# Rebalancing the attention mask tiles between the Scalar and Vector engines, with a deeper relu ring and a new SBUF layout for the ring and the masks

A Trainium2 kernel in raw Bass, reviewed for correctness before it was run.

## The reference

~~~python
import numpy as np
import jax
import jax.numpy as jnp
def _softmax(x, axis=-1):
    return jax.nn.softmax(x, axis=axis)
def _gelu(x):
    return jax.nn.gelu(x, approximate=True)
def _silu(x):
    return jax.nn.silu(x)
def _sigmoid(x):
    return jax.nn.sigmoid(x)
def _layernorm(x, axis=-1, eps=1e-05):
    m = jnp.mean(x, axis=axis, keepdims=True)
    v = jnp.var(x, axis=axis, keepdims=True)
    return (x - m) / jnp.sqrt(v + eps)
def _scatter_add(tgt, idx, src, axis=0):
    return tgt.at[idx].add(src)
def _segment_sum(src, seg, n):
    return jax.ops.segment_sum(src, seg, n)
kernel_name = 'mk_adj_ffn_d1_adj_r2_e5c3f9'
def setup_inputs(seed: int=0):
    np.random.seed(seed)
    _w = jnp.asarray
    def _rec_inputs():
        import jax
        import jax.numpy as jnp
        _gk = jax.random.key(seed)
        x = -0.0002928 + 1 * jax.random.normal(jax.random.fold_in(_gk, 1), (2048, 512), jnp.float32)
        _w = (1.0 + jnp.arange(2048, dtype=jnp.float32)) ** (-0.5)
        _w = _w / _w.mean()
        _pij = jnp.clip(0.0078125 * _w[:, None] * _w[None, :], 0.0, 1.0)
        _a = jax.random.uniform(jax.random.fold_in(_gk, 2), (2048, 2048)) < _pij
        _af = _a.astype(jnp.float32)
        adj = _af
        return (x, adj)
    x, adj = _rec_inputs()
    def _L0_gnn_setup():
        import jax, jax.numpy as jnp
        import numpy as np
        N = 2048
        D_IN = 512
        H = 16
        DH = D_IN // H
        ALPHA = 0.2
        MASK_VAL = -65500.0
        key = jax.random.key(seed)
        ks = jax.random.split(key, 7)
        x = jax.random.normal(ks[0], (N, D_IN), dtype=jnp.float32)
        adj = jax.random.randint(ks[1], (N, N), 0, 2).astype(jnp.float32)
        s = 1.0 / np.sqrt(D_IN)
        W_seq = jax.random.normal(ks[2], (D_IN, D_IN), dtype=jnp.float32) * s
        a1 = jax.random.normal(ks[3], (DH,), dtype=jnp.float32) / np.sqrt(DH)
        a2 = jax.random.normal(ks[4], (DH,), dtype=jnp.float32) / np.sqrt(DH)
        W_out = jax.random.normal(ks[5], (D_IN, D_IN), dtype=jnp.float32) * s
        b_out = jax.random.normal(ks[6], (D_IN,), dtype=jnp.float32) * 0.01
        return {'x': x, 'adj': adj, 'W_seq': W_seq, 'a1': a1, 'a2': a2, 'W_out': W_out, 'b_out': b_out}
    _L0_gnn_all = _L0_gnn_setup()
    _L0_gnn_in = {k: v for k, v in _L0_gnn_all.items() if k in ('W_seq', 'a1', 'a2', 'W_out', 'b_out')}
    del _L0_gnn_all
    def _L0_ffn_setup():
        import jax, jax.numpy as jnp
        import numpy as np
        NUM_EXPERTS = 8
        CAPACITY_FACTOR = 1.0
        key = jax.random.key(seed)
        k1, k2, k3, k4 = jax.random.split(key, 4)
        B, S, D, E, F = (8, 1024, 512, NUM_EXPERTS, 2048)
        x = jax.random.normal(k1, (B, S, D), dtype=jnp.float32)
        router_w = jax.random.normal(k2, (D, E), dtype=jnp.float32) * D ** (-0.5)
        w1 = jax.random.normal(k3, (E, D, F), dtype=jnp.float32) * D ** (-0.5)
        w2 = jax.random.normal(k4, (E, F, D), dtype=jnp.float32) * F ** (-0.5)
        return {'x': x, 'router_w': router_w, 'w1': w1, 'w2': w2}
    _L0_ffn_all = _L0_ffn_setup()
    _L0_ffn_in = {k: v for k, v in _L0_ffn_all.items() if k in ('router_w', 'w1', 'w2')}
    del _L0_ffn_all
    return {'x': x, 'adj': adj, 'L0_gnn_W_seq': _L0_gnn_in['W_seq'], 'L0_gnn_a1': _L0_gnn_in['a1'], 'L0_gnn_a2': _L0_gnn_in['a2'], 'L0_gnn_W_out': _L0_gnn_in['W_out'], 'L0_gnn_b_out': _L0_gnn_in['b_out'], 'L0_ffn_router_w': _L0_ffn_in['router_w'], 'L0_ffn_w1': _L0_ffn_in['w1'], 'L0_ffn_w2': _L0_ffn_in['w2']}
def reference(x, adj, L0_gnn_W_seq, L0_gnn_a1, L0_gnn_a2, L0_gnn_W_out, L0_gnn_b_out, L0_ffn_router_w, L0_ffn_w1, L0_ffn_w2):
    import jax
    import jax.numpy as jnp
    def _L0_gnn_ref(x, adj, W_seq, a1, a2, W_out, b_out):
        import jax, jax.numpy as jnp
        import numpy as np
        N = 2048
        D_IN = 512
        H = 16
        DH = D_IN // H
        ALPHA = 0.2
        MASK_VAL = -65500.0
        seq = (x @ W_seq).reshape(N, H, DH)
        score1 = jnp.einsum('nhd,d->hn', seq, a1)
        score2 = jnp.einsum('nhd,d->hn', seq, a2)
        scores = score1[:, :, None] + score2[:, None, :]
        scores = jax.nn.leaky_relu(scores, negative_slope=ALPHA)
        scores = scores + (1.0 - adj)[None, :, :] * MASK_VAL
        attn = jax.nn.softmax(scores, axis=-1)
        hidden = jnp.einsum('hij,jhd->ihd', attn, seq).reshape(N, D_IN)
        hidden = hidden @ W_out + b_out
        return jax.nn.elu(hidden)
    def _L0_ffn_ref(x, router_w, w1, w2):
        import jax, jax.numpy as jnp
        import numpy as np
        NUM_EXPERTS = 8
        CAPACITY_FACTOR = 1.0
        B, S, D = x.shape
        E = router_w.shape[1]
        T = B * S
        C = int(CAPACITY_FACTOR * T / E)
        x_flat = x.reshape(T, D)
        logits = x_flat @ router_w
        probs = jax.nn.softmax(logits, axis=-1)
        expert_idx = jnp.argmax(probs, axis=-1)
        gate = jnp.take_along_axis(probs, expert_idx[:, None], axis=1)[:, 0]
        onehot = jax.nn.one_hot(expert_idx, E, dtype=jnp.float32)
        pos_all = jnp.cumsum(onehot, axis=0) - 1.0
        pos = jnp.take_along_axis(pos_all, expert_idx[:, None], axis=1)[:, 0]
        pos = pos.astype(jnp.int32)
        keep = (pos < C).astype(x_flat.dtype)
        pos_c = jnp.clip(pos, 0, C - 1)
        expert_in = jnp.zeros((E, C, D), dtype=x_flat.dtype)
        expert_in = expert_in.at[expert_idx, pos_c].add(x_flat * keep[:, None])
        hidden = jax.nn.gelu(jnp.einsum('ecd,edf->ecf', expert_in, w1))
        expert_out = jnp.einsum('ecf,efd->ecd', hidden, w2)
        y = expert_out[expert_idx, pos_c] * (gate * keep)[:, None]
        return y.reshape(B, S, D)
    x = x + _L0_gnn_ref(_layernorm(x, axis=-1), adj, L0_gnn_W_seq, L0_gnn_a1, L0_gnn_a2, L0_gnn_W_out, L0_gnn_b_out)
    x = x + _L0_ffn_ref(_layernorm(x, axis=-1)[None], L0_ffn_router_w, L0_ffn_w1, L0_ffn_w2)[0]
    return x
_drawn_inputs = setup_inputs
def setup_inputs(seed=0):
    import zlib
    import numpy as np
    out = dict(_drawn_inputs(seed))
    spreads = {}
    factors = {'L0_gnn_b_out': 4.136}
    for name, (base, spread) in spreads.items():
        noise = np.random.default_rng([zlib.crc32(name.encode()), seed]).standard_normal(out[name].shape)
        drawn = base * np.exp(spread * noise) if base else spread * noise
        out[name] = jnp.asarray(drawn.astype(out[name].dtype))
    for name, factor in factors.items():
        out[name] = (out[name] * factor).astype(out[name].dtype)
    return out
~~~

## The kernel before

This version passed the check below.

Parts that the change does not touch are left out, as marked.

~~~python
from contextlib import ExitStack
import concourse.bass as bass
from concourse import mybir
ALU = mybir.AluOpType
ACT = mybir.ActivationFunctionType
AX = mybir.AxisListType
F32 = mybir.dt.float32
BF16 = mybir.dt.bfloat16
F16 = mybir.dt.float16
I32 = mybir.dt.int32
U8 = mybir.dt.uint8
F8 = mybir.dt.float8e4
U32 = mybir.dt.uint32
F32R = mybir.dt.float32r
P = 128
EPS = 1e-5
ALPHA = 0.2
LO = 2048.0
SHIFT = 256.0
STEEP = 2.0 ** 100
EDGE = 112.0
OFF = 4096
DVE_TILES = (2, 5, 7, 10, 12, 15)
def live(t, back, tiles):
    return not isinstance(t, int) or 0 <= t - back < tiles
def wait(eng, sem, count):
    if not isinstance(count, int) or count > 0:
        eng.wait_ge(sem, count)
class Steps:
    def __init__(self, eng, sem):
        self.eng, self.sem, self.base, self.n = eng, sem, 0, 0
    def done(self, ins):
        ins.then_inc(self.sem, 1)
        self.n += 1
        self.eng.wait_ge(self.sem, self.base + self.n)
def in_pairs(eng, tiles, first, last, body, steps=None, per=0):
    for t in range(first):
        body(t, t % 2)
    loops = (tiles - first) // 2
    if steps:
        start, steps.n, before = steps.base, 0, steps.n
        start = start + before
    with eng.Fori(0, loops) as i:
        for k in range(2):
            if steps:
                steps.base, steps.n = start + i * (2 * per) + k * per, 0
            body(i * 2 + (first + k), k)
            assert not steps or steps.n == per, (steps.n, per)
    if steps:
        steps.base, steps.n = start + loops * 2 * per, 0
    for t in range(tiles, last):
        body(t, t % 2)
def gnn_moe(nc, x, adj, W_seq, a1, a2, W_out, b_out, router_w, w1, w2, out):
    N, D = x.shape
    DH = a1.shape[0]
    H = D // DH
    E, _, F = w1.shape
    C = N // E
    T = N // P
    DK = D // P
    FT = F // P
    CT = C // P
    GP = FT // 2
    WC = 4
    FC = FT // WC
    DC = DH + 1
    VC = 2 * DC
    ROW = D + 4
    ACT_TILES = [j for j in range(T) if j not in DVE_TILES]
    NT, NM = 5, 8
    assert len(ACT_TILES) % NT == 0 and T % NM == 0
    s1T_dram = nc.dram_tensor("s1T_dram", (H, N), F32, kind="Internal").ap()
    slots_dram = nc.dram_tensor("slots_dram", (E * C, ROW), F32, kind="Internal").ap()
    with ExitStack() as ctx:
        def sem(name):
            return ctx.enter_context(nc.semaphore(name))
        CONST = 14336
        SIZE = 212608
        arena = ctx.enter_context(nc.sbuf_tensor("arena", [P, SIZE // 4], F32))
        cursor = [0]
        start_of = {}
        def at(offset, name, shape, dt):
            size = {F32: 4, F32R: 4, I32: 4, U32: 4, BF16: 2, F16: 2, U8: 1, F8: 1}[dt]
            n = size
            for s in shape[1:]:
                n *= s
            start_of[name] = offset
            cursor[0] = offset + (n + 31) // 32 * 32
            assert cursor[0] <= SIZE, (name, cursor[0])
            return nc.alloc_sbuf_tensor_at(name, shape, dt, offset=ARENA + offset)
        def after(name, shape, dt):
            return at(cursor[0], name, shape, dt)
        ARENA = 16512
        ident = at(0, "ident", [P, P], F32)
        ident_b = after("ident_b", [P, P], BF16)
        ones = after("ones", [H, P], F32)
        ones_b = after("ones_b", [P, P], BF16)
        earlier_b = after("earlier_b", [P, P], BF16)
        a_bc = after("a_bc", [P, 2, DH], F32)
        scores = after("scores", [P, T, 2 * H], F32)
        uu = after("uu", [P, H, T, 2], F32)
        uuV = after("uuV", [P, H, T, 2], F32)
        AA = after("AA", [P, H, T, 2], F32)
        neg_b = after("neg_b", [P, H, T], F32)
        steep_b = after("steep_b", [P, H, T], F32)
        steep_now = after("steep_now", [P, 2, T], F32)
        bmax = after("bmax", [P, H], F32)
        bmaxT = after("bmaxT", [H, 1], F32)
        bdiag = after("bdiag", [H, H], F32)
        B_bc = after("B_bc", [P, H], F32)
        stats = after("stats", [P, 2, 6], F32)
        mean = after("mean", [P, 2], F32)
        tile_stats = after("tile_stats", [P, T, 6], F32)
        rstd = after("rstd", [P, T], F32)
        newton = [after(f"newton{k}", [P, T], F32) for k in range(2)]
        deg = after("deg", [P, 2], F32)
        lonely = after("lonely", [P, 2], F32)
        router_sb = after("router_sb", [P, DK, E], F32)
        rden = after("rden", [P, 2, H], F32)
        logits = after("logits", [P, T, E], F32)
        rank8 = after("rank8", [P, E], F32)
        first8 = after("first8", [P, E], F32)
        rank8_i = after("rank8_i", [P, E], I32)
        first8_i = after("first8_i", [P, E], I32)
        slot_i = after("slot_i", [P, T], U32)
        assert cursor[0] <= CONST, cursor[0]
        adjT = at(CONST, "adjT", [P, T, N], U8)
        above = [after(f"above{k}", [P, N], U8) for k in range(2)]
        hid = at(CONST + T * N * 2, "hid", [P, T, H, DC], F32)
        tables = [after(f"tables{k}", [P, T, 3 * VC], F16) for k in range(2)]
        value = after("value", [P, T, VC], F32)
        both = after("both", [P, T, VC], F32)
        seq = after("seq", [P, T, D], F32)
        a_row = [after(f"a_row{k}", [P, N], F32) for k in range(2)]
        relus = [after(f"relu{k}", [P, N], F8) for k in range(NT)]
        masks = [after(f"mask{k}", [P, N], U8) for k in range(NM)]
        adj_in = [at(start_of["hid"], "adj_in0", [P, N], F32), after("adj_in1", [P, N], F32)]
        adj_b = [after(f"adj_b{k}", [P, N], BF16) for k in range(2)]
        x_in = [after(f"x_in{k}", [P, D], F32) for k in range(2)]
        xn = [after(f"xn{k}", [P, D], F32) for k in range(2)]
        assert cursor[0] <= start_of["tables0"]
        slot_init = at(start_of["tables0"], "slot_init", [P, ROW], F32)
        wseq_sb = at(start_of["a_row0"], "wseq_sb", [P, DK, D], F32)
        w_times_a = after("w_times_a", [P, 2, DK, D // 2], F32)
        xnT = [after(f"xnT{k}", [P, DK, P], F32) for k in range(2)]
        w_score = after("w_score", [P, DK, 2 * H], F32)
        assert cursor[0] <= start_of["mask0"]
        s1T = at(start_of["mask0"], "s1T", [H, N], F32)
        sumB = [after(f"sumB{k}", [P, H, T], F32) for k in range(6)]
        rows = at(CONST, "rows", [P, T, ROW], F32)
        wout_sb = after("wout_sb", [P, DK, D], F32)
        bout_bc = after("bout_bc", [P, D], F32)
        heads = [after(f"heads{k}", [P, D], F32) for k in range(2)]
        headsT = [after(f"headsT{k}", [P, DK, P], F32) for k in range(2)]
        z = [after(f"z{k}", [P, D], F32) for k in range(2)]
        xn2 = [after(f"xn2_{k}", [P, D], F32) for k in range(2)]
        xn2T = [after(f"xn2T{k}", [P, DK, P], F32) for k in range(2)]
        assert cursor[0] <= start_of["hid"], (cursor[0], start_of["hid"])
        def parts(offset, name, shape):
            raw = at(offset, f"{name}_raw", shape, F32)
            lo = at(offset, f"{name}_lo", shape, F32R)
            return raw, after(f"{name}_hi", shape, F32R), lo
        W_BASE = SIZE - 2 * WC * 2 * FC * D * 4
        w2_raw, w2_hi, w2_lo = zip(*(parts(W_BASE + c * 2 * FC * D * 4, f"w2_{c}", [P, FC, D]) for c in range(WC)))
        w1_raw, w1_hi, w1_lo = zip(*(parts(W_BASE + (WC + c) * 2 * FC * D * 4, f"w1_{c}", [P, DK, F // WC]) for c in range(WC)))
        xT_hi = [at(CONST, "xT_hi0", [P, DK, C], F32R), after("xT_hi1", [P, DK, C], F32R)]
        xT_lo = [after(f"xT_lo{k}", [P, DK, C], F32R) for k in range(2)]
        h_raw, h_hi, h_lo = parts(cursor[0], "h", [P, FT, C])
        slot_rows = [after("slot_rows0", [P, ROW], F32)]
        slot_rows += [after(f"slot_rows{k}", [P, ROW], F32) for k in range(1, 2 * CT)]
        slot_xn = [after(f"slot_xn{k}", [P, D], F32) for k in range(CT)]
        y = [after(f"y{k}", [P, D], F32) for k in range(CT)]
        assert cursor[0] <= W_BASE, (cursor[0], W_BASE)
        ez = [at(start_of["scores"], "ez0", [P, D], F32), at(start_of["uu"], "ez1", [P, D], F32)]
        rt = [at(start_of["heads0"] + 512 * k, f"rt{k}", [P, T, E], F32) for k in range(8)]
        rt1 = [at(start_of["heads0"] + 4096 + 64 * k, f"rt1_{k}", [P, T], F32) for k in range(6)]
        cum_b = at(start_of["heads0"] + 4608, "cum_b", [P, T, E], BF16)
        oh_b = at(start_of["heads0"] + 4864, "oh_b", [P, T, E], BF16)
        ps = ctx.enter_context(nc.psum_tensor("ps", [P, 8, 512], F32))
        node_ps = ps[:, :, :].rearrange("p b (i c) -> p (b i) c", i=2)
        pool_step, dve_step = sem("pool_step"), sem("dve_step")
        consts = sem("consts")
        wseq_in, a_in, slot_init_out = sem("wseq_in"), sem("a_in"), sem("slot_init_out")
        x_loaded = [sem(f"x_loaded{k}") for k in range(2)]
        adj_loaded = [sem(f"adj_loaded{k}") for k in range(2)]
        wa_products, wa_ready = sem("wa_products"), sem("wa_ready")
        xn_ready, deg_ready, adjb_ready = sem("xn_ready"), sem("deg_ready"), sem("adjb_ready")
        xn_turned, adj_turned0, adj_turned1 = sem("xn_turned"), sem("adj_turned0"), sem("adj_turned1")
        xnT_ready, adjT_half0, adjT_half1 = sem("xnT_ready"), sem("adjT_half0"), sem("adjT_half1")
        seq_product, seq_ready = sem("seq_product"), sem("seq_ready")
        s1_turned, s1T_ready, s1T_out = sem("s1_turned"), sem("s1T_ready"), sem("s1T_out")
        bmax_ready, bmax_turned = sem("bmax_ready"), sem("bmax_turned")
        bdiag_ready, bmax_spread = sem("bdiag_ready"), sem("bmax_spread")
        var_ready, dev_ready = sem("var_ready"), sem("dev_ready")
        args_ready, exps_ready, factors_ready = sem("args_ready"), sem("exps_ready"), sem("factors_ready")
        a_row_in = [sem(f"a_row_in{k}") for k in range(2)]
        relu_ready, above_ready = sem("relu_ready"), sem("above_ready")
        mask_ready, mask_used = sem("mask_ready"), sem("mask_used")
        value_ready, table_ready = sem("value_ready"), sem("table_ready")
        head_summed, lo_ready, sums_free = sem("head_summed"), sem("lo_ready"), sem("sums_free")
        head_done = sem("head_done")
        post_in, rows_in = sem("post_in"), sem("rows_in")
        heads_ready, heads_turned, headsT_ready = sem("heads_ready"), sem("heads_turned"), sem("headsT_ready")
        proj_product, z_ready, ez_ready = sem("proj_product"), sem("z_ready"), sem("ez_ready")
        xn2_ready, xn2_turned, xn2T_ready = sem("xn2_ready"), sem("xn2_turned"), sem("xn2T_ready")
        logit_product, logits_ready, x1_out = sem("logit_product"), sem("logits_ready"), sem("x1_out")
        top_gap, top_exp, onehot_ready = sem("top_gap"), sem("top_exp"), sem("onehot_ready")
        counts_ready, slots_ready, scattered = sem("counts_ready"), sem("slots_ready"), sem("scattered")
        token_number = sem("token_number")
        waited = sem("waited")
        w1_in, w2_in = ([sem(f"w{m}_in{c}") for c in range(WC)] for m in (1, 2))
        w_hi_ready, w_ready, w2_used = sem("w_hi_ready"), sem("w_ready"), sem("w2_used")
        xT_hi_ready, h_hi_ready = sem("xT_hi_ready"), sem("h_hi_ready")
        slot_in = [sem(f"slot_in{k}") for k in range(2)]
        sx_ready, sx_turned, xT_ready = sem("sx_ready"), sem("sx_turned"), sem("xT_ready")
        h_product, h_ready, y_product, y_ready = sem("h_product"), sem("h_ready"), sem("y_product"), sem("y_ready")
# ... lines 217 to 342 left out
        def _(act):
            def prepare(t, k):
                if live(t, 0, T):
                    wait(act, adj_turned1, t - 1)
                    act.wait_ge(adj_loaded[k], (t // 2 + 1) * 16 if isinstance(t, int) else (t - k) * 8 + 16)
                    act.activation(adj_b[k][:], adj_in[k][:], ACT.Copy, accum_out=deg[:, k:k + 1]).then_inc(deg_ready, 1)
                if live(t, 1, T):
                    q = 1 - k
                    act.wait_ge(xn_turned, t)
# ... lines 352 to 371 left out
            def head(h, k):
                for n, j in enumerate(ACT_TILES):
                    if n == 0:
                        act.wait_ge(a_row_in[k], (h // 2 + 1) * 16 if isinstance(h, int) else (h - k) * 8 + 16)
                        act.wait_ge(value_ready, h + 1)
                    wait_apart(act, mask_ready, (h if n >= NT else h - 1) * T + ACT_TILES[n - NT] + 1)
                    act.activation(relus[n % NT][:], a_row[k][:], ACT.Relu, scale=STEEP, bias=steep_now[:, k, j:j + 1],
                                   saturate=False).then_inc(relu_ready, 1)
                    if n == 1 and live(h, 1, H):
                        evacuate_low(h - 1)
            head(0, 0)
# ... lines 383 to 387 left out
            def post(t, k):
                if live(t, 2, T):
                    act.wait_ge(z_ready, t - 1)
                    wait(act, xn2_ready, t - 3)
                    act.activation(ez[k][:], z[k][:], ACT.Exp).then_inc(ez_ready, 1)
                if live(t, 0, T):
                    act.wait_ge(heads_turned, t + 1)
                    wait(act, proj_product, t - 1)
                    act.activation(headsT[k][:].rearrange("p a b -> p (a b)"), ps[:, k, :], ACT.Copy).then_inc(headsT_ready, 1)
                if live(t, 3, T):
                    q = 1 - k
                    act.wait_ge(xn2_turned, t - 2)
# ... lines 400 to 437 left out
        def _(dve):
# ... lines 439 to 466 left out
            def prepare(t, k):
                if live(t, 2, T):
                    dve.wait_ge(seq_product, t - 1)
                    copy(seq[:, bass.ds(t - 2, 1), :].rearrange("p o d -> p (o d)"), ps[:, 2 + k, :])
                    copy(scores[:, bass.ds(t - 2, 1), :].rearrange("p o d -> p (o d)"), ps[:, 6, 0:2 * H]).then_inc(seq_ready, 1)
                if live(t, 0, T):
                    dve.wait_ge(x_loaded[k], (t // 2 + 1) * 16 if isinstance(t, int) else (t - k) * 8 + 16)
                    wait(dve, xn_turned, t - 1)
# ... lines 475 to 477 left out
                    dve.tensor_scalar(adj_b[k][:], adj_b[k][:], lonely[:, k:k + 1], EDGE, ALU.add, ALU.mult).then_inc(adjb_ready, 1)
                if live(t, 1, T):
                    dve.wait_ge(adj_turned1, t)
                    copy(adjT[:, T // 2:T, bass.ds((t - 1) * P, P)],
                                    ps[:, 5, :].bitcast(BF16).rearrange("p (j i) -> p j i", i=P)).then_inc(adjT_half1, 1)
                if isinstance(t, int) and t == 0:
                    sum_w_times_a()
            in_pairs(dve, T, 2, T + 2, prepare, steps, 3)
            inverse_deviation(tile_stats, 1)
            dve.wait_ge(seq_ready, T)
            steps.done(dve.tensor_tensor(scores[:], scores[:], rstd[:].unsqueeze(2).broadcast_to([P, T, 2 * H]), ALU.mult))
            dve.tensor_reduce(bmax[:], scores[:, :, H:2 * H].rearrange("p t h -> p h t"), AX.X, ALU.max).then_inc(bmax_ready, 1)
            for g in range(4):
                dve.wait_ge(s1_turned, g + 1)
                dve.tensor_copy(s1T[:, g * 512:(g + 1) * 512], ps[0:H, g, :]).then_inc(s1T_ready, 1)
            dve.wait_ge(bmax_turned, 1)
            steps.done(dve.tensor_reduce(bmaxT[:], ps[0:H, 4, 0:P], AX.X, ALU.max))
            dve.tensor_scalar(bdiag[:], ident[0:H, 0:H], bmaxT[:, 0:1], None, ALU.mult).then_inc(bdiag_ready, 1)
            dve.wait_ge(bmax_spread, 1)
            steps.done(dve.tensor_copy(B_bc[:], ps[:, 5, 0:H]))
            B_all = B_bc[:].unsqueeze(2).broadcast_to([P, H, T])
            s1 = scores[:, :, 0:H].rearrange("p t h -> p h t")
            s2 = scores[:, :, H:2 * H].rearrange("p t h -> p h t")
            dve.tensor_tensor(sumB[0][:], s2, B_all, ALU.subtract).then_inc(args_ready, 1)
            steps.done(dve.tensor_tensor(sumB[1][:], s1, B_all, ALU.add))
            dve.tensor_scalar(sumB[4][:], sumB[1][:], 0.0, None, ALU.min).then_inc(args_ready, 1)
            dve.tensor_scalar(sumB[5][:], sumB[1][:], 0.0, None, ALU.max).then_inc(args_ready, 1)
            dve.tensor_scalar(neg_b[:], s2, -1.0, None, ALU.mult)
            dve.tensor_scalar(steep_b[:], s2, STEEP, None, ALU.mult).then_inc(factors_ready, 1)
            dve.wait_ge(exps_ready, 2)
            dve.tensor_scalar(uu[:, :, :, 0], sumB[2][:], SHIFT * LO, None, ALU.mult)
            steps.done(dve.tensor_scalar(uu[:, :, :, 1], sumB[3][:], -SHIFT * LO, None, ALU.mult))
            steps.done(dve.tensor_tensor(uuV[:], uu[:], rstd[:].unsqueeze(1).unsqueeze(3).broadcast_to([P, H, T, 2]), ALU.mult))
            def values(h, k):
                dve.tensor_scalar(steep_now[:, k, :], steep_b[:, bass.ds(h, 1), :].rearrange("p o t -> p (o t)"), 1.0, None, ALU.mult)
                v = value[:].rearrange("p t (b c) -> p t b c", b=2)
                u, uV = (a[:, bass.ds(h, 1), :, :].rearrange("p o t b -> p (o t) b") for a in (uu, uuV))
                dve.tensor_tensor(v[:, :, :, 0:DH], seq[:, :, bass.ds(h * DH, DH)].unsqueeze(2).broadcast_to([P, T, 2, DH]),
                                  uV.unsqueeze(3).broadcast_to([P, T, 2, DH]), ALU.mult)
                dve.tensor_copy(v[:, :, :, DH], u).then_inc(value_ready, 1)
            def split(h, k):
                dve.wait_ge(value_ready, h + 1)
                tb = tables[k]
                steps.done(dve.tensor_scalar(tb[:, :, 0:VC], value[:], 1.0 / LO, None, ALU.mult))
                steps.done(dve.scalar_tensor_tensor(out=tb[:, :, VC:2 * VC], in0=tb[:, :, 0:VC], scalar=-LO, in1=value[:],
                                                    op0=ALU.mult, op1=ALU.add))
                dve.tensor_scalar(tb[:, :, 2 * VC:3 * VC].rearrange("p t (b c) -> p t b c", b=2),
                                  tb[:, :, 0:2 * VC].rearrange("p t (b c) -> p t b c", b=2)[:, :, :, DC:VC],
                                  -1.0, None, ALU.mult).then_inc(table_ready, 1)
            def combine(h):
                for half in range(2):
                    s = slice(half * T // 2, (half + 1) * T // 2)
                    dve.wait_ge(lo_ready, h * 2 + half + 1)
                    ins = dve.tensor_tensor(both[:, s, :], node_ps[:, s, 0:VC], both[:, s, :], ALU.add).then_inc(sums_free, 1)
                dve.wait_ge(sums_free, h * 2 + 4)
                b4 = both[:].rearrange("p t (b c) -> p t b c", b=2)
                A = AA[:, bass.ds(h, 1), :, :].rearrange("p o t b -> p (o t) b").unsqueeze(3).broadcast_to([P, T, 2, DC])
                steps.done(dve.tensor_tensor(b4, b4, A, ALU.mult))
                dve.tensor_tensor(hid[:, :, bass.ds(h, 1), :].rearrange("p t o c -> p t (o c)"), b4[:, :, 0, :], b4[:, :, 1, :],
                                  ALU.add).then_inc(head_done, 1)
            dve.sem_inc(sums_free, 2)
            dve.wait_ge(slot_init_out, 16)
            values(0, 0)
            split(0, 0)
            dve.wait_ge(factors_ready, 1)
            dve.wait_ge(adjT_half0, T)
            dve.wait_ge(adjT_half1, T)
            dve.wait_ge(exps_ready, 4)
            dve.wait_ge(s1T_out, 16)
            def head(h, k):
                def compare(d):
                    j = DVE_TILES[d]
                    dve.tensor_scalar(above[d % 2][:], a_row[k][:], neg_b[:, bass.ds(h, 1), j:j + 1].rearrange("p o q -> p (o q)"),
                                      EDGE, ALU.is_gt, ALU.mult).then_inc(above_ready, 1)
                dve.wait_ge(a_row_in[k], (h // 2 + 1) * 16 if isinstance(h, int) else (h - k) * 8 + 16)
                compare(0)
                r = d = 0
                for j in range(T):
                    if j < NM:
                        wait(dve, mask_used, h * T + j + 1 - NM)
                    else:
                        dve.wait_ge(mask_used, h * T + j + 1 - NM)
                    if j in DVE_TILES:
                        dve.wait_ge(above_ready, h * len(DVE_TILES) + d + 1)
                        source, d = above[d % 2], d + 1
                    else:
                        dve.wait_ge(relu_ready, h * len(ACT_TILES) + r + 1)
                        source, r = relus[r % NT], r + 1
                    dve.tensor_tensor(masks[j % NM][:].bitcast(I32), source[:].bitcast(I32), adjT[:, j, :].bitcast(I32),
                                      ALU.bitwise_and).then_inc(mask_ready, 1)
                    if j in DVE_TILES and d < len(DVE_TILES):
                        compare(d)
                    if j == 2 and live(h, 1, H):
                        combine(h - 1)
                    if not isinstance(h, int) or h + 1 < H:
                        if j == 6:
                            values(h + 1, 1 - k)
                        if j == 12:
                            split(h + 1, 1 - k)
            head(0, 0)
            per = 3
            start = steps.base + steps.n
            with dve.Fori(0, (H - 2) // 2) as i:
                for k in range(2):
                    steps.base, steps.n = start + i * (2 * per) + k * per, 0
                    head(i * 2 + (1 + k), 1 - k)
                    assert steps.n == per
            steps.base, steps.n = start + (H - 2) * per, 0
            head(H - 1, 1)
            combine(H - 1)
            dve.wait_ge(head_done, H)
            dve.wait_ge(post_in, 32)
            dve.wait_ge(rows_in, 16 * T)
            def post(t, k):
                if live(t, 5, T):
                    q = 1 - k
                    dve.wait_ge(logit_product, t - 4)
                    copy(logits[:, bass.ds(t - 5, 1), :].rearrange("p o e -> p (o e)"), ps[:, 6 + q, 0:E]).then_inc(logits_ready, 1)
                if live(t, 0, T):
                    hd = hid[:, bass.ds(t, 1), :, :].rearrange("p o h c -> p (o h) c")
                    steps.done(dve.reciprocal(rden[:, k, :], hd[:, :, DH]))
                    wait(dve, heads_turned, t - 1)
                    dve.tensor_tensor(heads[k][:].rearrange("p (h c) -> p h c", c=DH), hd[:, :, 0:DH],
                                      rden[:, k, :].unsqueeze(2).broadcast_to([P, H, DH]), ALU.mult).then_inc(heads_ready, 1)
                if live(t, 2, T):
                    dve.wait_ge(proj_product, t - 1)
                    dve.tensor_tensor(z[k][:], ps[:, 2 + k, :], bout_bc[:], ALU.add).then_inc(z_ready, 1)
                if live(t, 3, T):
                    q = 1 - k
                    row = rows[:, bass.ds(t - 3, 1), 0:D].rearrange("p o d -> p (o d)")
                    dve.wait_ge(ez_ready, t - 2)
                    steps.done(dve.tensor_scalar(ez[q][:], ez[q][:], 1.0, -1.0, ALU.min, ALU.add))
                    steps.done(dve.scalar_tensor_tensor(out=ez[q][:], in0=z[q][:], scalar=0.0, in1=ez[q][:], op0=ALU.max, op1=ALU.add))
                    steps.done(dve.tensor_tensor(ez[q][:], row, ez[q][:], ALU.add))
                    copy(row, ez[q][:])
                    wait(dve, xn2_turned, t - 4)
                    center(xn2[q][:], ez[q][:], q, t - 3, tile_stats, xn2_ready)
            in_pairs(dve, T, 6, T + 5, post, steps, 6)
            dve.wait_ge(logits_ready, T)
            dve.wait_ge(heads_turned, T)
            dve.wait_ge(consts, 8)
            inverse_deviation(tile_stats, 2)
            steps.done(dve.tensor_tensor(newton[0][:], tile_stats[:, :, 1], tile_stats[:, :, 4], ALU.add))
            dve.tensor_scalar(rows[:, :, D + 2], newton[0][:], 0.5, None, ALU.mult)
            dve.tensor_copy(rows[:, :, D + 3], rstd[:])
            steps.done(dve.tensor_tensor(logits[:], logits[:], rstd[:].unsqueeze(2).broadcast_to([P, T, E]), ALU.mult))
            top = rt1[0]
            steps.done(dve.tensor_reduce(top[:], logits[:], AX.X, ALU.max))
            top_all = top[:].unsqueeze(2).broadcast_to([P, T, E])
            dve.tensor_tensor(rt[0][:], logits[:], top_all, ALU.subtract).then_inc(top_gap, 1)
            dve.tensor_copy(first8[:], first8_i[:])
            dve.tensor_copy(rank8[:], rank8_i[:])
            steps.done(dve.tensor_tensor(rt[2][:], logits[:], top_all, ALU.is_equal))
            steps.done(dve.tensor_tensor(rt[2][:], rt[2][:], first8[:].unsqueeze(1).broadcast_to([P, T, E]), ALU.mult))
            steps.done(dve.tensor_reduce(rt1[1][:], rt[2][:], AX.X, ALU.max))
            steps.done(dve.tensor_tensor(rt[3][:], rt[2][:], rt1[1][:].unsqueeze(2).broadcast_to([P, T, E]), ALU.is_equal))
            steps.done(dve.tensor_copy(oh_b[:], rt[3][:]))
            steps.done(dve.memset(rt[4][:], 0.0))
            steps.done(dve.tensor_copy(rt[4][:, 1:T, :], rt[3][:, 0:T - 1, :]))
            a, b, d = rt[4], rt[5], 1
            while d < T:
                dve.tensor_copy(b[:, 0:d, :], a[:, 0:d, :])
                steps.done(dve.tensor_tensor(b[:, d:T, :], a[:, d:T, :], a[:, 0:T - d, :], ALU.add))
                a, b, d = b, a, 2 * d
            dve.tensor_copy(cum_b[:], a[:]).then_inc(onehot_ready, 1)
            dve.wait_ge(top_exp, 1)
            steps.done(dve.tensor_reduce(rt1[2][:], rt[1][:], AX.X, ALU.add))
            dve.reciprocal(rows[:, :, D], rt1[2][:])
            steps.done(dve.tensor_tensor(rt[6][:], rt[3][:], rank8[:].unsqueeze(1).broadcast_to([P, T, E]), ALU.mult))
            steps.done(dve.tensor_reduce(rt1[3][:], rt[6][:], AX.X, ALU.add))
            dve.wait_ge(counts_ready, 1)
            steps.done(dve.tensor_tensor(rt[7][:], ps[:, 0, 0:T * E].rearrange("p (t e) -> p t e", e=E), rt[3][:], ALU.mult))
            steps.done(dve.tensor_reduce(rt1[4][:], rt[7][:], AX.X, ALU.add))
            steps.done(dve.tensor_scalar(rt1[5][:], rt1[4][:], float(C), float(OFF), ALU.is_ge, ALU.mult))
# ... lines 652 to 669 left out
            def expert(e, k, more):
                for g in range(GP):
# ... lines 672 to 674 left out
                    if g % 2 == 0:
                        second_part(w2_lo[g // 2], w2_raw[g // 2], w2_hi[g // 2], e * 2 * WC + WC + g // 2 + 1)
                    if g == 3 and more:
                        norm_slots(e + 1, 1 - k)
                if more:
# ... lines 680 to 700 left out
        def _(pe):
# ... lines 702 to 707 left out
            def prepare(t, k):
                if live(t, 1, T):
                    q = 1 - k
                    pe.wait_ge(xnT_ready, t)
                    wait(pe, seq_ready, t - 2)
                    for d in range(DK):
                        pe.matmul(ps[:, 2 + q, :], xnT[q][:, d, :], wseq_sb[:, d, :], start=(d == 0), stop=(d == DK - 1))
                    if isinstance(t, int) and t == 1:
                        pe.wait_ge(wa_ready, 4)
                    wait(pe, seq_ready, t - 1)
                    for d in range(DK):
                        ins = pe.matmul(ps[:, 6, 0:2 * H], xnT[q][:, d, :], w_score[:, d, :], start=(d == 0), stop=(d == DK - 1))
                    ins.then_inc(seq_product, 1)
                if live(t, 0, T):
                    pe.wait_ge(xn_ready, t + 1)
                    wait(pe, xnT_ready, t - 1)
# ... lines 724 to 746 left out
            with pe.Fori(0, H // 2) as i:
                for k in range(2):
# ... lines 749 to 751 left out
                    for j in range(T):
                        wait_apart(pe, mask_ready, h * T + j + 1)
                        for n in range(T):
                            if j == 0 and n % (T // 2) == 0:
                                wait_apart(pe, sums_free, h * 2 + 1 + n // (T // 2))
                            cols = slice(n * P, (n + 1) * P)
                            ins = pe.matmul(node_ps[:, n, 0:2 * VC], masks[j % NM][:, cols].bitcast(F8), tb[:, j, 0:2 * VC],
                                            start=(j == 0 and n % 2 == 0), stop=False, skip_group_check=True)
                            if n == T - 1:
                                ins.then_inc(mask_used, 1)
                            ins = pe.matmul(node_ps[:, n, 0:2 * VC].rearrange("p (b c) -> p b c", b=2)[:, :, DC:VC],
                                            adjT[:, j, cols].bitcast(F8), tb[:, j, 2 * VC:3 * VC].rearrange("p (b c) -> p b c", b=2),
                                            start=False, stop=(j == T - 1), skip_group_check=True)
                            if j == T - 1 and (n + 1) % (T // 2) == 0:
                                ins.then_inc(head_summed, 1)
            pe.wait_ge(post_in, 32)
            pe.wait_ge(sums_free, 2 * H + 2)
            def post(t, k):
                q = 1 - k
                if live(t, 1, T):
                    pe.wait_ge(headsT_ready, t)
                    wait(pe, z_ready, t - 2)
                    for d in range(DK):
                        ins = pe.matmul(ps[:, 2 + q, :], headsT[q][:, d, :], wout_sb[:, d, :], start=(d == 0), stop=(d == DK - 1))
                    ins.then_inc(proj_product, 1)
                if live(t, 4, T):
                    pe.wait_ge(xn2T_ready, t - 3)
                    wait(pe, logits_ready, t - 5)
                    for d in range(DK):
                        ins = pe.matmul(ps[:, 6 + k, 0:E], xn2T[k][:, d, :], router_sb[:, d, :], start=(d == 0), stop=(d == DK - 1))
                    ins.then_inc(logit_product, 1)
                if live(t, 0, T):
                    pe.wait_ge(heads_ready, t + 1)
                    wait(pe, headsT_ready, t - 1)
                    turn(k, heads[k], heads_turned)
                if live(t, 3, T):
                    pe.wait_ge(xn2_ready, t - 2)
                    wait(pe, xn2T_ready, t - 4)
# ... lines 790 to 800 left out
            def expert(e, k, more):
                def product(dst, a_hi, a_lo, b_hi, b_lo, first, last):
                    for n, (a, b) in enumerate(((a_hi, b_hi), (a_hi, b_lo), (a_lo, b_hi))):
                        ins = pe.matmul(dst, a, b, start=first and n == 0, stop=last and n == 2, skip_group_check=True)
                    return ins
                pe.wait_ge(xT_ready, e * CT + CT)
                for g in range(GP):
# ... lines 808 to 811 left out
                    for f in range(2 * g, 2 * g + 2):
                        cols = slice((f - c * FC) * P, (f - c * FC + 1) * P)
                        for d in range(DK):
                            ins = product(ps[:, g % 4, (f % 2) * C:(f % 2 + 1) * C], w1_hi[c][:, d, cols], w1_lo[c][:, d, cols],
                                          xT_hi[k][:, d, :], xT_lo[k][:, d, :], f % 2 == 0 and d == 0, d == DK - 1)
                    ins.then_inc(h_product, 1)
                if more:
                    turn_slots(e + 1)
                for f in range(FT):
# ... lines 821 to 825 left out
                    for c in range(CT):
# ... lines 827 to 831 left out
                        if f == FT - 1:
                            ins.then_inc(y_product, 1)
                    if f % FC == FC - 1 and f < FT - 1:
                        ins.then_inc(w2_used, 1)
            pe.wait_ge(slots_ready, 1)
# ... lines 837 to 844 left out
_INS = ["x", "adj", "L0_gnn_W_seq", "L0_gnn_a1", "L0_gnn_a2", "L0_gnn_W_out", "L0_gnn_b_out",
        "L0_ffn_router_w", "L0_ffn_w1", "L0_ffn_w2"]
def kernel(**inputs):
# ... lines 848 to 853 left out
    for name in _INS:
        a = _np.ascontiguousarray(inputs[name])
        arrays[f"in_{name}_dram"] = a
        args.append(nc.dram_tensor(f"in_{name}_dram", a.shape, _mybir.dt.from_np(a.dtype), kind="ExternalInput").ap())
    out = nc.dram_tensor("out_0_dram", inputs["x"].shape, _mybir.dt.float32, kind="ExternalOutput").ap()
# ... lines 859 to 862 left out
~~~

## The change

The change moves one of the sixteen mask comparisons per head from the Vector engine to the Scalar engine, so that eleven tiles come from `Relu` and five from `is_gt`. Each of the eleven relu tiles gets its own buffer, which lets the Scalar engine run up to a whole head ahead of the Vector engine. The buffers go into the free space behind `adjT` and `above`, and the masks are pinned to the end of the arena. The Vector engine also folds the previous head's sums before it starts its next comparison, so that the tensor engine gets its PSUM back sooner.

~~~diff
--- before.py
+++ after.py
@@ -19,9 +19,9 @@
 SHIFT = 256.0
 STEEP = 2.0 ** 100
 EDGE = 112.0
 OFF = 4096
-DVE_TILES = (2, 5, 7, 10, 12, 15)
+DVE_TILES = (2, 5, 8, 11, 14)
 def live(t, back, tiles):
     return not isinstance(t, int) or 0 <= t - back < tiles
 def wait(eng, sem, count):
     if not isinstance(count, int) or count > 0:
@@ -66,9 +66,9 @@
     DC = DH + 1
     VC = 2 * DC
     ROW = D + 4
     ACT_TILES = [j for j in range(T) if j not in DVE_TILES]
-    NT, NM = 5, 8
+    NT, NM = 11, 8
     assert len(ACT_TILES) % NT == 0 and T % NM == 0
     s1T_dram = nc.dram_tensor("s1T_dram", (H, N), F32, kind="Internal").ap()
     slots_dram = nc.dram_tensor("slots_dram", (E * C, ROW), F32, kind="Internal").ap()
     with ExitStack() as ctx:
@@ -125,16 +125,19 @@
         slot_i = after("slot_i", [P, T], U32)
         assert cursor[0] <= CONST, cursor[0]
         adjT = at(CONST, "adjT", [P, T, N], U8)
         above = [after(f"above{k}", [P, N], U8) for k in range(2)]
+        relus = [after(f"relu{k}", [P, N], F8) for k in range(NT)]
+        assert cursor[0] <= CONST + T * N * 2
         hid = at(CONST + T * N * 2, "hid", [P, T, H, DC], F32)
         tables = [after(f"tables{k}", [P, T, 3 * VC], F16) for k in range(2)]
         value = after("value", [P, T, VC], F32)
         both = after("both", [P, T, VC], F32)
         seq = after("seq", [P, T, D], F32)
         a_row = [after(f"a_row{k}", [P, N], F32) for k in range(2)]
-        relus = [after(f"relu{k}", [P, N], F8) for k in range(NT)]
-        masks = [after(f"mask{k}", [P, N], U8) for k in range(NM)]
+        a_row_end = cursor[0]
+        masks = [at(SIZE - (NM - k) * N, f"mask{k}", [P, N], U8) for k in range(NM)]
+        assert a_row_end <= start_of["mask0"]
         adj_in = [at(start_of["hid"], "adj_in0", [P, N], F32), after("adj_in1", [P, N], F32)]
         adj_b = [after(f"adj_b{k}", [P, N], BF16) for k in range(2)]
         x_in = [after(f"x_in{k}", [P, D], F32) for k in range(2)]
         xn = [after(f"xn{k}", [P, D], F32) for k in range(2)]
@@ -564,12 +567,12 @@
                         dve.wait_ge(relu_ready, h * len(ACT_TILES) + r + 1)
                         source, r = relus[r % NT], r + 1
                     dve.tensor_tensor(masks[j % NM][:].bitcast(I32), source[:].bitcast(I32), adjT[:, j, :].bitcast(I32),
                                       ALU.bitwise_and).then_inc(mask_ready, 1)
+                    if j == 2 and live(h, 1, H):
+                        combine(h - 1)
                     if j in DVE_TILES and d < len(DVE_TILES):
                         compare(d)
-                    if j == 2 and live(h, 1, H):
-                        combine(h - 1)
                     if not isinstance(h, int) or h + 1 < H:
                         if j == 6:
                             values(h + 1, 1 - k)
                         if j == 12:
~~~

## The check

The check is the build for the chip, then a run in the instruction-level simulator with its race detector on. The run must end, and the outputs must be finite and agree with the reference within bounds. The ways it can end:

A. it passes
B. a data race: two accesses to the same memory (SBUF, PSUM or DRAM) that nothing orders, a PSUM bank conflict among them
C. a semaphore race: a wait that different increments can meet, or an increment or clear that is not ordered with a wait and can change what the wait sees
D. deadlock or hang: instructions wait on each other for ever, whether the build finds the cycle, the simulator stops, or the run times out
E. NaN or inf turns up in an output or on the way
F. wrong values: finite, but they differ from the reference by more than the check allows
G. a read of memory that was never written or still holds another tile's data, or an access out of bounds
H. the build refuses the kernel: no space, an operand or instruction that the hardware rules do not allow, or a check of the builder such as low-precision accumulation
I. the chip stops the program with an error

## The review, before the run

**Space.** `CONST` is 14336. `adjT` takes 32768 bytes, `above` 4096 and eleven relus 22528, so they end at `CONST`+59392, below the asserted 65536.
- `hid` stays at 79872 and `a_row` ends at 183936.
- `mask0` is now at 212608 − 16384 = 196224, so the new assert holds.
- `w_score` ends at 188544, below `mask0`.
- `s1T` plus six `sumB` end at 210560, within `SIZE`.

**Overlays.** The relus now share bytes with `wout_sb` (`CONST`+33024 to 41216), `bout_bc`, `heads`, `headsT`, `z` and `xn2`.
- The old `wout_sb` already covered `above1`, whose last reader was mask 15 of the last head. A load that was safe then must follow every mask, and so every relu read.
- The engine writes to this area follow `combine(H - 1)`, and hence all masks.
- `bout_bc` formerly lay on free bytes and its load is not shown. It shares `post_in` with `wout_sb`, so it probably sits behind the same wait.
- The masks now coincide with the `w1_3` chunk. That chunk formerly covered masks 1 to 7, including the last one used. `w1_2` now covers less than before.
- Nothing visible uses the new relu bytes during `prepare`.

**Relu ring.** There are eleven `ACT_TILES` and `NT` is 11, so `n >= NT` never holds and `ACT_TILES[n - NT]` is `ACT_TILES[n]`. The wait becomes `(h - 1) * T + j + 1`, which is the mask that consumed this same buffer one head earlier. For head 0 it is at most 0. The Vector engine reads `relus[r % NT]` with `r` reset per head, so the indices match. `relu_ready` rises by 11 per head and `above_ready` by 5, and the visible waits use the list lengths.

**`steep_now`, `value` and `tables`.** `values(h + 1)` at tile 6 comes after waits for all of head h−1's relus. `split` waits for its reads of `value`. `tables[1-k]` is rewritten after `mask_used` has passed into head h.

**Deadlock.** In head h the Scalar engine issues tiles 0 and 1 and then `evacuate_low(h - 1)`, which waits for the tensor engine to finish head h−1. All masks of h−1 have their sources by then.
- The Vector engine needs relus 0 and 1 and its own `compare(0)` for tile 2, then enters `combine`. Tile 3 comes later.
- Mask 2 needs `mask_used` at h·16−5, which lies in head h−1.
- Moving `combine` before `compare(1)` adds no cycle. The step count per head stays three.

**`above`, the least trusted place.** `compare` writes `above[d % 2]`, and `d` restarts at 0 each head.
- With six tiles, the wait on `compare(5)` at tile 15 proved mask 12's read of `above[0]` complete before the next head wrote it.
- With five tiles, mask 14 reads `above[0]` (d = 4). Mask 15 follows, then the next head's `compare(0)` writes `above[0]`.
- Between them stand `mask_used >= h*T + 8`, `relu_ready` and `a_row_in`. No visible wait among these proves mask 14 finished.
- What remains is program order on one engine: a later write after an earlier read. The Trainium skill's page "VectorE: DVE Perf Modes" reports stale data for a same-engine read-after-write. This is the other direction, with a full instruction between, so the values are right.
- A detector that demands a completion wait even for same-engine write-after-read would call it a race.
- Inside a head every such reuse is covered by the wait on the intervening `compare`. The read-after-write is covered by `above_ready`.

**PSUM.** `combine` and `evacuate_low` still hand over by halves through `lo_ready` and `sums_free`. Only the position of `combine` relative to a comparison changed.

**Numerics.** `STEEP` is a power of two, so the sign of `STEEP*(a + s2)` agrees with `a > -s2`. ANDed with `adjT`, both sources give 0x70 or 0. The moved tiles keep their values, and each relu buffer is written in full before it is read.

**Balance.** The counts, addresses and cross-engine orders all close. The parity of `above` is open only if same-engine write-after-read counts as unordered. The old code happened to cover every visible case of it, so it gives no proof either way.

Chances: A 0.52, B 0.37, C 0.02, D 0.03, E 0.01, F 0.02, G 0.01, H 0.01, I 0.01.

Forecast: A.

## The result

The version failed with a data race.

~~~text
RaceCondition: Single-core race (core 0)
WRITE(above0_83) without proper synchronization with prior op READ(above0_83) which is DVE instruction #219, but this WRITE is only synchronized with DVE instructions through #216.
Prior Instruction I-1759 : DVE TensorTensor wait:S[above_ready]>=5 out=[dt.int32@mask6_110_set:[[512, 128], [1, 512]]] in=[dt.int32@above0_83_set:[[512, 128], [1, 512]], dt.int32@adjT_82_set+7168:[[8192, 128], [1, 512]]] op=AluOpType.bitwise_and  update:S[mask_ready]++1
Current Instruction I-1775 : DVE TensorScalarPtr out=[dt.uint8@above0_83_set:[[2048, 128], [1, 2048]]] in=[dt.float32@a_row1_103_set:[[2048, 128], [1, 2048]], dt.float32@neg_b_59_set:R[DVE_tmp_1784][[256, 128], [1, 1]], 112] op0=AluOpType.is_gt reverse0=False op1=AluOpType.mult reverse1=False apply_transpose=False is_tensor_scalar_addr=False is_scalar_tensor_tensor=False is_tensor_tensor_scan=False negate_second_output=False  update:S[above_ready]++1
~~~

## The repair

A later version passed the same check. Against the failing version:

~~~diff
--- before.py
+++ after.py
@@ -119,19 +119,19 @@
         rden = after("rden", [P, 2, H], F32)
         logits = after("logits", [P, T, E], F32)
         rank8 = after("rank8", [P, E], F32)
         first8 = after("first8", [P, E], F32)
         rank8_i = after("rank8_i", [P, E], I32)
         first8_i = after("first8_i", [P, E], I32)
         slot_i = after("slot_i", [P, T], U32)
         assert cursor[0] <= CONST, cursor[0]
         adjT = at(CONST, "adjT", [P, T, N], U8)
-        above = [after(f"above{k}", [P, N], U8) for k in range(2)]
+        above = [after(f"above{k}", [P, N], U8) for k in range(len(DVE_TILES))]
         relus = [after(f"relu{k}", [P, N], F8) for k in range(NT)]
         assert cursor[0] <= CONST + T * N * 2
         hid = at(CONST + T * N * 2, "hid", [P, T, H, DC], F32)
         tables = [after(f"tables{k}", [P, T, 3 * VC], F16) for k in range(2)]
         value = after("value", [P, T, VC], F32)
         both = after("both", [P, T, VC], F32)
         seq = after("seq", [P, T, D], F32)
         a_row = [after(f"a_row{k}", [P, N], F32) for k in range(2)]
         a_row_end = cursor[0]
@@ -544,31 +544,31 @@
             split(0, 0)
             dve.wait_ge(factors_ready, 1)
             dve.wait_ge(adjT_half0, T)
             dve.wait_ge(adjT_half1, T)
             dve.wait_ge(exps_ready, 4)
             dve.wait_ge(s1T_out, 16)
             def head(h, k):
                 def compare(d):
                     j = DVE_TILES[d]
-                    dve.tensor_scalar(above[d % 2][:], a_row[k][:], neg_b[:, bass.ds(h, 1), j:j + 1].rearrange("p o q -> p (o q)"),
+                    dve.tensor_scalar(above[d][:], a_row[k][:], neg_b[:, bass.ds(h, 1), j:j + 1].rearrange("p o q -> p (o q)"),
                                       EDGE, ALU.is_gt, ALU.mult).then_inc(above_ready, 1)
                 dve.wait_ge(a_row_in[k], (h // 2 + 1) * 16 if isinstance(h, int) else (h - k) * 8 + 16)
                 compare(0)
                 r = d = 0
                 for j in range(T):
                     if j < NM:
                         wait(dve, mask_used, h * T + j + 1 - NM)
                     else:
                         dve.wait_ge(mask_used, h * T + j + 1 - NM)
                     if j in DVE_TILES:
                         dve.wait_ge(above_ready, h * len(DVE_TILES) + d + 1)
-                        source, d = above[d % 2], d + 1
+                        source, d = above[d], d + 1
                     else:
                         dve.wait_ge(relu_ready, h * len(ACT_TILES) + r + 1)
                         source, r = relus[r % NT], r + 1
                     dve.tensor_tensor(masks[j % NM][:].bitcast(I32), source[:].bitcast(I32), adjT[:, j, :].bitcast(I32),
                                       ALU.bitwise_and).then_inc(mask_ready, 1)
                     if j == 2 and live(h, 1, H):
                         combine(h - 1)
                     if j in DVE_TILES and d < len(DVE_TILES):
                         compare(d)
~~~

## Which parts matter

Each of these was run through the same check:

- only the part of the repair at lines 128 to 128 (from `above = [after(f"above{k}", [P, N], U8) for k in range(2)]`) of the failing version: failed with a data race, as before
- only the part of the repair at lines 553 to 553 (from `dve.tensor_scalar(above[d % 2][:], a_row[k][:], neg_b[:, bass.ds(h, 1)`) of the failing version: was refused by the build ("IndexError: list index out of range /   line 440, in gnn_moe: @block.vector /   line 580, in _: head(0, 0)")
- only the part of the repair at lines 565 to 565 (from `source, d = above[d % 2], d + 1`) of the failing version: was refused by the build ("IndexError: list index out of range /   line 862, in kernel: gnn_moe(nc, *args, out) /   line 440, in gnn_moe: @block.vector")
- the repair without its part at lines 128 to 128 (from `above = [after(f"above{k}", [P, N], U8) for k in range(2)]`) of the failing version: was refused by the build ("IndexError: list index out of range /   line 440, in gnn_moe: @block.vector /   line 580, in _: head(0, 0)")
- the repair without its part at lines 553 to 553 (from `dve.tensor_scalar(above[d % 2][:], a_row[k][:], neg_b[:, bass.ds(h, 1)`) of the failing version: read memory that it had not written, or went out of bounds ("RuntimeError: Attempt to read data for sbuf tensor above2_85 (id: 43) accessed memory that's uninitialized")
- the repair without its part at lines 565 to 565 (from `source, d = above[d % 2], d + 1`) of the failing version: failed with a data race, as before

## Why

**The fault.** `DVE_TILES` went from six entries to five, while `above` stayed a ring of two, indexed `above[d % 2]` with `d` restarting at 0 in every head. With six tiles, the last comparison of a head used `above[1]` and the next head's `compare(0)` used `above[0]`. With five, the last is d = 4, so two comparisons in a row write `above[0]`. At the head boundary the pair has become a single buffer.

**The tool's pair.**
- The read takes `adjT_82_set+7168`. That is 28672 bytes, or 14 rows of 2048, so tile 14, and mask 14 % 8 is `mask6`. Its wait is `above_ready>=5`, so the head is 0.
- The write takes `a_row1` and an `above0` output, and the first such write after mask 14 is `compare(0)` of head 1, in the first trip of the Vector engine's loop.

**Why #216.** After mask 12, `split` issues three instructions. The second goes through `steps.done`, so it is waited for. The third only raises `table_ready`, and the Vector engine does not wait for that here. Then come masks 13, 14 and 15. Counting back from mask 14 as #219 gives mask 13 as #218, the third `split` instruction as #217 and the waited one as #216. This assumes that the tool numbers only compute instructions, and the count fits exactly.

The later waits prove nothing newer:
- Mask 14's `above_ready` wait proves `compare(4)` finished, which precedes #216.
- Mask 15's `mask_used` wait asks for 8, so it proves masks 0 to 7.
- Mask 15's relu depends on masks of the previous head at most.
- The `a_row_in` wait is for a DMA, and the message shows that it brought no newer order.

No wait therefore proves that mask 14 finished reading before `compare(0)` overwrites its source. The detector does not count program order between these two Vector instructions.

**Before the change.** Mask 12 was the last reader of `above[0]`. `compare(5)` and then `split` followed it. `split` waited for two of its own instructions, and mask 15 waited for `compare(5)`. Either wait covered the next head's write.

**The repair.** It gives each comparison its own buffer. Mask 14 then reads `above[4]`, which is next written by `compare(4)` of the following head. Before that, mask 2 of that head waits for its `compare(0)`, which comes after mask 14 in the queue. `above[0]` is last read by mask 2. Mask 5 waits for `compare(1)`, which follows mask 2, so the next `compare(0)` is covered too. This is a real completion order through existing waits, with no check switched off.

**Which lines matter.** All three are needed together.
- The larger list alone still races, because nothing uses the new buffers.
- Either index change without the list ends in `IndexError`.
- Without the change at the read, mask 14 still takes `above[4 % 2]` and the race remains.
- Without the change at the write, `above2` is read unwritten.

The five buffers make `adjT`, `above` and the relus 32768 + 10240 + 22528 = 65536 bytes, exactly what the assert allows.

The eleven relus, the moved masks and the earlier `combine` all stay in the passing version, so none of them is the fault.

**Not settled.** The same pair exists by the code at every later head boundary, but the tool shows only the first. Keeping two buffers and carrying the parity across heads should also work (not run).

## On a chip

Probably only the checker objects: mask 15 lies between the read and the overwrite on one engine. The Trainium skill's page "PSUM — Partial Sum Buffer" calls the Vector engine's queue strict FIFO, and its page "VectorE: DVE Perf Modes" describes a pipeline flush after each operation, though it says that the flush is not a data-visibility fence and that an operation which is not held starts earlier. The stale data measured on that page is for a read after a write, not a write after a read, and no chip run is shown, so this is inferred.

## The review in hindsight

The review named the cause exactly: mask 14 and the next head's `compare(0)` both on `above[0]`, with no wait between them proving the read done. It gave B 0.37 and still forecast A.

The step that went wrong is not "This is the other direction, with a full instruction between, so the values are right", which nothing shown contradicts, but leaving the parity "open only if same-engine write-after-read counts as unordered" and then weighing that towards a pass. Right values do not close the matter when the check runs a race detector. The review assumed, without support, that program order on one engine was more likely than not to satisfy that detector.

It also wrote that the old code "happened to cover every visible case of it, so it gives no proof either way". That is right as to proof, but the observation was still a hint. The visible code makes the Vector engine wait on its own semaphores in many places, such as in `Steps.done` and in `dve.wait_ge(above_ready, ...)`. A change that removes the cover for one reuse in such code is the suspicion to follow. By the review's own rule of waits, the suspicion had not been closed by any line.

## What to carry to other kernels

When a list of work items changes length, recount every ring whose index restarts per trip: if the count is not a multiple of the ring size, the last item of one trip and the first of the next can share a buffer. For that pair, name the wait that proves the last reader complete. A wait for the producer does not prove that its consumer finished, and the race detector run here did not accept program order on one engine in place of such a wait.
